# A change to a kernel

A Trainium2 kernel in Tile for eight cores. Each change is traced through the code before it is run; then its result is given, and at the end why.

## The inputs

From the reference program:

~~~python
kernel_name = 'mk_adj_preln_d4_adj_128_13c5c0'
~~~

The reference program's inputs, by name, type and shape, before any split over the cores:

~~~text
x: bfloat16 [32, 512, 128]
adj: bfloat16 [512, 512]
L0_gnn_others_weight: bfloat16 [128, 128]
L0_gnn_self_weight: bfloat16 [128, 128]
L0_gnn_att_weight: bfloat16 [256, 1]
L1_gnn_Wp: bfloat16 [128, 128]
L1_gnn_bp: bfloat16 [128]
L1_gnn_a_src: bfloat16 [128]
L1_gnn_a_dst: bfloat16 [128]
L1_gnn_gat_g: bfloat16 [128]
L1_gnn_gat_b: bfloat16 [128]
L1_gnn_eps: bfloat16 [1]
L1_gnn_W1: bfloat16 [128, 128]
L1_gnn_b1: bfloat16 [128]
L1_gnn_mlp_g: bfloat16 [128]
L1_gnn_mlp_b: bfloat16 [128]
L1_gnn_W2: bfloat16 [128, 128]
L1_gnn_b2: bfloat16 [128]
L2_gnn_W: bfloat16 [128, 128]
L2_gnn_a: bfloat16 [256, 1]
L2_gnn_bias: bfloat16 [128]
L3_gnn_W: bfloat16 [2, 128, 128]
L3_gnn_e: bfloat16 [1, 256]
L3_gnn_bias: bfloat16 [128]
~~~

## The kernel

This version passes the check below. Parts that the changes do not touch are left out, as marked.

~~~python
import concourse.bass as bass
from concourse import mybir
from concourse.libnrt import PhysicalAddress, get_dma_mask_from_physical, logical_to_physical_core_id
ACT = mybir.ActivationFunctionType
OP = mybir.AluOpType
BF = mybir.dt.bfloat16
F32 = mybir.dt.float32
NB = 4
CL = 28.0
WARM = 0
def input_shard_spec():
    return {"x": (("core_a", "core_b", "hbm"), None, None)}
def kernel(tc, ins, outs):
    nc = tc.nc
    V, S, G, PE, SP = nc.vector, nc.scalar, nc.gpsimd, nc.tensor, nc.sync
    ins = {k: v[tuple(slice(None) for _ in v.shape)] for k, v in ins.items()}
    out = outs[0][:, :, :]
    with (
        tc.sbuf_pool(name="cst", bufs=1) as cst,
        tc.sbuf_pool(name="big", bufs=1) as big,
        tc.sbuf_pool(name="wk", bufs=1) as wk,
        tc.psum_pool(name="pbg", bufs=2) as pbg,
    ):
        cur = [0]
        def ps(name):
            return pbg.tile([128, 4, 128], F32, name=name, tag=f"pb{cur[0]}")
        def pt(name):
            return pbg.tile([128, 4, 128], BF, name=name, tag=f"pb{cur[0]}")
        def sm(name):
            return pbg.tile([128, 128], F32, name=name, tag=f"pb{cur[0]}")
        def tmp(shape, dt, name, tag):
            return wk.tile(shape, dt, name=name, tag=tag[1:] if tag[0] == "@" else f"{tag}_{cur[0]}")
        S.preload_act_table_set("natural_log_exp_and_others")
        ones = cst.tile([128, 128], BF, name="ones")
        G.memset(ones[:], 1.0)
        idn = cst.tile([128, 128], BF, name="idn")
        G.affine_select(out=idn[:], in_=ones[:], pattern=[[-1, 128]], compare_op=OP.is_equal, fill=0.0, base=0, channel_multiplier=1)
        col = lambda n: ins[n].rearrange("(o u) -> o u", u=1)
        row = lambda n: ins[n].rearrange("(u f) -> u f", u=1)
        X = [big.tile([128, 4, 128], BF, name=f"x{b}") for b in range(NB)]
        def load_x(b):
            SP.dma_start(out=X[b][:].rearrange("p (a c) f -> p a (c f)", a=2),
                         in_=ins["x"][b].rearrange("(a p c) f -> p a (c f)", a=2, c=2))
        av = cst.tile([128, 6], BF, name="av")
        adj = big.tile([128, 4, 512], BF, name="adj")
        wo, wp, wg, w1, wsf, w2 = (cst.tile([128, 128], BF, name=n) for n in ("wo", "wp", "wg", "w1", "wsf", "w2"))
        w3 = cst.tile([128, 2, 128], BF, name="w3")
        cols = cst.tile([128, 7], BF, name="cols")
        rw1 = cst.tile([1, 128], BF, name="rw1")
        rw3 = cst.tile([2, 128], BF, name="rw3")
        ecol = cst.tile([128, 3], BF, name="ecol")
        load_x(0)
        S.dma_start(out=wo[:], in_=ins["L0_gnn_others_weight"])
        S.dma_start(out=av[:, 0:2], in_=ins["L0_gnn_att_weight"].rearrange("(h o) u -> o (h u)", h=2))
        SP.dma_start(out=adj[:].rearrange("p (a c) j -> p a (c j)", a=2),
                     in_=ins["adj"].rearrange("(a p c) j -> p a (c j)", a=2, c=2))
        load_x(1)
        S.dma_start(out=wp[:], in_=ins["L1_gnn_Wp"])
        S.dma_start(out=wg[:], in_=ins["L2_gnn_W"])
        G.dma_start(out=av[:, 2:3], in_=col("L1_gnn_a_src"))
        G.dma_start(out=av[:, 3:4], in_=col("L1_gnn_a_dst"))
        G.dma_start(out=cols[:, 0:1], in_=col("L1_gnn_bp"))
        G.dma_start(out=av[:, 4:6], in_=ins["L2_gnn_a"].rearrange("(h o) u -> o (h u)", h=2))
        load_x(2)
        SP.dma_start(out=wsf[:], in_=ins["L0_gnn_self_weight"])
        load_x(3)
        SP.dma_start(out=w1[:], in_=ins["L1_gnn_W1"])
        for i, n in ((4, "L1_gnn_gat_g"), (5, "L1_gnn_gat_b"), (6, "L1_gnn_b1")):
            G.dma_start(out=cols[:, i:i + 1], in_=col(n))
        for i, n in ((1, "L1_gnn_mlp_g"), (2, "L1_gnn_mlp_b")):
            SP.dma_start(out=cols[:, i:i + 1], in_=col(n))
        SP.dma_start(out=cols[:, 3:4], in_=col("L1_gnn_eps").to_broadcast([128, 1]))
        bcol = cst.tile([128, 1], BF, name="bcol")
        SP.dma_start(out=bcol[:], in_=col("L2_gnn_bias"))
        SP.dma_start(out=w2[:], in_=ins["L1_gnn_W2"])
        SP.dma_start(out=rw1[:], in_=row("L1_gnn_b2"))
        SP.dma_start(out=ecol[:, 0:2], in_=ins["L3_gnn_e"].rearrange("u (h t) -> t (u h)", h=2))
        SP.dma_start(out=ecol[:, 2:3], in_=ins["L3_gnn_e"][0:1, 255:256].to_broadcast([128, 1]))
        SP.dma_start(out=w3[:], in_=ins["L3_gnn_W"].rearrange("k f g -> f k g"))
        V.memset(rw3[:], -1.0)
        SP.dma_start(out=rw3[0:1, :], in_=row("L3_gnn_bias"))
        epst = cst.tile([128, 1], F32, name="epst")
        V.memset(epst[:], 1e-5)
        tiny = cst.tile([128, 1], F32, name="tiny")
        V.memset(tiny[:], 1e-36)
        neg1 = cst.tile([128, 1], F32, name="neg1")
        V.memset(neg1[:], -1.0)
        ones5 = cst.tile([128, 512], BF, name="ones5")
        V.memset(ones5[:], 1.0)
        sel = cst.tile([128, 16], BF, name="sel")
        V.memset(sel[:], 0.0)
        cen = cst.tile([128, 128], BF, name="cen")
        V.tensor_scalar(cen[:], idn[:], -1.0 / 128, None, OP.add)
        def nat(tile3, t):
            a, c = t // 2, t % 2
            return tile3[:, 256 * a:256 * a + 256].rearrange("p (q c) -> p q c", c=2)[:, :, c]
        def ts(t):
            return slice(t * 128, t * 128 + 128)
        def flat(t):
            return t[:].rearrange("p a b -> p (a b)")
        MN = big.tile([128, 4, 512], BF, name="MN")
        MT = big.tile([128, 4, 512], BF, name="MT")
        A2 = big.tile([128, 4, 512], BF, name="A2")
        deg2 = cst.tile([128, 4], F32, name="deg2")
        we = cst.tile([128, 2, 4], BF, name="we")
        wpc = cst.tile([128, 128], BF, name="wpc")
        w1c = cst.tile([128, 128], BF, name="w1c")
        bd4 = cst.tile([4, 4, 128], BF, name="bd4")
        cf = cst.tile([128, 9], F32, name="cf")
        whi = cst.tile([128, 2, 3], BF, name="whi")
        wlo = cst.tile([128, 2, 3], BF, name="wlo")
        cadd = cst.tile([128, 3, 4], F32, name="cadd")
        def setup_scores0():
            pw = pt("pw0")
            PE.transpose(pw[:, 0, :], wo[:], idn[:])
            woT = cst.tile([128, 128], BF, name="woT")
# ... lines 117 to 119 left out
            wv = cst.tile([128, 3], F32, name="wv0")
            V.tensor_copy(out=wv[:, 1:3], in_=psw[:, 0:2])
            V.tensor_tensor(out=wv[:, 0:1], in0=wv[:, 1:2], in1=wv[:, 2:3], op=OP.add)
            h0 = cst.tile([128, 3], BF, name="h0")
            V.tensor_copy(out=h0[:], in_=wv[:])
            l0 = cst.tile([128, 3], BF, name="l0")
            V.tensor_tensor(out=l0[:], in0=wv[:], in1=h0[:], op=OP.subtract)
            for k, src in ((0, h0), (1, l0)):
                V.tensor_copy(out=we[:, :, k:k + 1], in_=src[:, 0:1].unsqueeze(1).to_broadcast([128, 2, 1]))
                V.tensor_copy(out=we[:, :, 2 + k], in_=src[:, 1:3])
        def setup_masks():
            V.tensor_scalar(MN[:], adj[:], 0.0, None, OP.is_gt)
            yield
            for kt in range(4):
                if kt:
                    yield
                pm = pt("pm")
                for it in range(4):
                    PE.transpose(pm[:, it, :], nat(MN[:, it, :], kt), idn[:])
                S.copy(out=MT[:, kt, :], in_=flat(pm))
            yield
            pd2 = sm("pd2")
            for kt in range(4):
                for it in (2, 3):
                    PE.matmul(pd2[:, kt:kt + 1], nat(MN[:, it, :], kt), ones[:, 0:1], start=(it == 2), stop=(it == 3))
            V.tensor_scalar(deg2[:], pd2[:, 0:4], 1e-5, None, OP.max)
        def setup_rest():
            wT = cst.tile([128, 3, 128], BF, name="wT")
            pw = pt("pw")
            for i, w in enumerate((wp, wg, w1)):
                PE.transpose(pw[:, i, :], w[:], idn[:])
            V.tensor_copy(out=wT[:], in_=pw[:, 0:3, :])
            bpb = cst.tile([128, 128], BF, name="bpb")
# ... lines 153 to 160 left out
            ws = cst.tile([128, 3, 3], F32, name="ws")
            pv3 = psw[:, 0:6].rearrange("p (g k) -> p g k", k=2)
            for k, (src, f) in enumerate(((0, -0.8), (1, 0.2), (1, 0.8))):
                V.tensor_scalar(ws[:, :, k], pv3[:, :, src], f, None, OP.mult)
            V.tensor_copy(out=whi[:], in_=ws[:, 0:2, :])
            V.tensor_tensor(out=wlo[:], in0=ws[:, 0:2, :], in1=whi[:], op=OP.subtract)
            V.tensor_copy(out=cadd[:], in_=ws[:, 2, :].unsqueeze(2).to_broadcast([128, 3, 4]))
            pc = ps("pcw")
            PE.matmul(pc[:, 0, :], wT[:, 0, :], cen[:], start=True, stop=True)
# ... lines 170 to 183 left out
        ef = cst.tile([128, 2], F32, name="ef")
        de = cst.tile([128, 2], F32, name="de")
        ecol32 = cst.tile([128, 1], F32, name="ecol32")
        chk = cst.tile([128, 8], F32, name="chk")
        def setup_ef():
            V.tensor_copy(out=ecol32[:], in_=ecol[:, 2:3])
            V.tensor_scalar(de[:], ecol[:, 0:2], ecol[:, 2:3], None, OP.subtract)
            V.tensor_scalar(ef[:], de[:], 40.0, -40.0, OP.min, OP.max)
            S.activation(ef[:], ef[:], ACT.Exp)
        dev = big.tile([128, 4, 512], BF, name="dev")
        def setup_checks():
            pd = sm("pdall")
            for g, f in enumerate((lambda k, t: MT[:, k, ts(t)], lambda k, t: nat(MN[:, k, :], t), lambda k, t: dev[:, k, ts(t)])):
                for t in range(4):
                    for k in range(4):
                        PE.matmul(pd[:, 8 * g + t:8 * g + t + 1], f(k, t), ones[:, 0:1], start=(k == 0), stop=(k == 3))
            V.tensor_reduce(out=chk[:, 0:2], in_=pd[:, 0:16].rearrange("p (g t) -> p g t", g=2)[:, :, 0:4], op=OP.min, axis=AX)
            V.tensor_reduce(out=chk[:, 2:3], in_=pd[:, 16:20], op=OP.max, axis=AX)
            V.tensor_reduce(out=chk[:, 3:4], in_=de[:], op=OP.max, axis=AX, apply_absolute_value=True)
            V.tensor_scalar(chk[:, 0:2], chk[:, 0:2], 0.5, None, OP.is_lt)
            V.tensor_scalar(chk[:, 2:3], chk[:, 2:3], 1e-12, None, OP.is_gt)
            V.tensor_scalar(chk[:, 3:4], chk[:, 3:4], 40.0, None, OP.is_gt)
        def flag():
            V.tensor_reduce(out=chk[:, 4:5], in_=SC[:].rearrange("p b k -> p (b k)"), op=OP.max, axis=AX, apply_absolute_value=True)
            V.tensor_reduce(out=chk[:, 5:6], in_=UV[:].rearrange("p b l k -> p (b l k)"), op=OP.max, axis=AX, apply_absolute_value=True)
            V.tensor_scalar(chk[:, 4:5], chk[:, 4:5], 60.0, None, OP.is_gt)
            V.tensor_scalar(chk[:, 5:6], chk[:, 5:6], 24.0, None, OP.is_gt)
            c16 = cst.tile([128, 1], BF, name="c16")
            V.tensor_reduce(out=c16[:], in_=chk[:, 0:6], op=OP.max, axis=AX)
            pf = sm("pflag")
            PE.matmul(pf[0:1, 0:1], c16[:], ones[:, 0:1], start=True, stop=True)
            fl = cst.tile([1, 1], mybir.dt.int32, name="fl")
            V.tensor_scalar(fl[:], pf[0:1, 0:1], 1.0, None, OP.min)
            return fl
        def setup_a2():
            G.tensor_copy(out=A2[:], in_=MT[:])
            for t in range(4):
                V.scalar_tensor_tensor(A2[:, t, ts(t)], idn[:], cf[:, 2:3], MT[:, t, ts(t)], OP.mult, OP.add)
        SC = big.tile([128, NB, 6], F32, name="SC")
        UV = big.tile([128, NB, 2, 12], F32, name="UV")
        def keep_warm(tile, n=1):
            if slow_now[0]:
                return
            for _ in range(n):
                PE.matmul(flat(tile), idn[:], flat(MT)[:, 0:512], start=True, stop=True)
        slow_now = [False]
        def spread(col, name):
            rb = ps(name)
            for t in range(4):
                PE.matmul(rb[:, t, :], col[:, t:t + 1].to_broadcast([128, 128]), idn[:], start=True, stop=True)
            return rb
        def square_sums(sq):
            ss = sm("ss")
            for t in range(4):
                PE.matmul(ss[:, t:t + 1], sq[:, ts(t)], ones[:, 0:1], start=True, stop=True)
            return ss
# ... lines 240 to 253 left out
        def inv_std(ss, eps):
            rs = tmp([128, 4], F32, name="rs", tag="rs")
            S.activation(rs[:], ss[:, 0:4], ACT.Ln, scale=1.0 / 128, bias=eps[:])
            rs16 = tmp([128, 4], BF, name="rs16", tag="rs16")
            S.activation(rs16[:], rs[:], ACT.Exp, scale=-0.5)
            return rs16
        AX = mybir.AxisListType.X
        FILL = 9e15
        def softmax_rows(sc, mask, name):
            pen = tmp([128, 512], F32, name="pen", tag="pen")
            dims = dict(a=2, c=2) if len(mask.shape) == 4 else None
            view = (lambda t: t[:].rearrange("p (a c q) -> p a c q", **dims)) if dims else (lambda t: t[:])
            V.tensor_scalar(view(pen), mask, FILL, -FILL, OP.mult, OP.add)
            V.tensor_tensor(out=view(sc), in0=view(sc), in1=mask, op=OP.mult)
# ... lines 268 to 275 left out
        def spread2(col, n, name):
            hi = tmp([128, 4], BF, name="hi", tag="hi")
            lo = tmp([128, 4], BF, name="lo", tag="lo")
            V.tensor_copy(out=hi[:, 0:n], in_=col)
            V.tensor_tensor(out=lo[:, 0:n], in0=col, in1=hi[:, 0:n], op=OP.subtract)
            rb = ps(name)
            for t in range(n):
                PE.matmul(rb[:, t, :], hi[:, t:t + 1].to_broadcast([128, 128]), idn[:], start=True, stop=False)
                PE.matmul(rb[:, t, :], lo[:, t:t + 1].to_broadcast([128, 128]), idn[:], start=False, stop=True)
            out_ = tmp([128, 4, 128], F32, name="spr", tag="spr")
            V.tensor_copy(out=out_[:], in_=rb[:])
            return out_
        def slow_layer0(XT, hT, sc0):
# ... lines 289 to 296 left out
            E = tmp([128, 4, 512], BF, name="E", tag="E")
# ... lines 298 to 315 left out
        def slow_attention(ph, uvr, rs, weighted):
# ... lines 317 to 319 left out
            hp = tmp([128, 4, 128], BF, name="hp", tag="hp")
            V.tensor_tensor(out=hp[:], in0=ph[:], in1=rs[:].unsqueeze(2).to_broadcast([128, 4, 128]), op=OP.mult)
            vB = spread2(uv2[:, 1, :], 4, "vB")
            E = tmp([128, 4, 512], BF, name="E", tag="E")
            qv = lambda t, it: t[:, it, :].rearrange("p (a q c) -> p a c q", a=2, c=2)
            for it in range(4):
                sc = tmp([128, 512], F32, name="sc", tag="sc")
# ... lines 327 to 329 left out
                W = tmp([128, 512], BF, name="W", tag="W")
# ... lines 331 to 343 left out
        def layer0(b, slow=False):
# ... lines 345 to 348 left out
            XT = tmp([128, 512], BF, name="XT", tag="XT")
            S.copy(out=XT[:], in_=flat(pT))
            yield
            xr, lv = yield from fstats(XT)
# ... lines 353 to 357 left out
            hT = tmp([128, 512], BF, name="hT", tag="hT")
            r4 = lambda t: t[:].rearrange("f (a c) p -> f a c p", a=2)
            marks[b] = V.tensor_tensor(out=hT[:].rearrange("f (a p c) -> f a c p", a=2, c=2), in0=r4(rb), in1=r4(xr), op=OP.mult).ins
            yield
# ... lines 362 to 392 left out
            z = tmp([128, 2, 4], F32, name="z", tag="z")
            qb = p32[:, 4:6].unsqueeze(1).to_broadcast([128, 2, 2])
            V.tensor_tensor(out=z[:, 0, :].rearrange("p (a c) -> p a c", a=2), in0=deg2[:].rearrange("p (a c) -> p a c", a=2),
                            in1=qb, op=OP.mult)
# ... lines 397 to 402 left out
            g2 = tmp([128, 4, 128], BF, name="g2", tag="g2")
            V.tensor_tensor(out=g1[:], in0=pho[:], in1=z[:, 0, :].unsqueeze(2).to_broadcast([128, 4, 128]), op=OP.mult)
            for t in range(4):
                S.activation(g2[:, t, :], pho[:, t, :], ACT.Copy, scale=z[:, 1, t:t + 1])
            yield
            pa = ps("pa")
            for h in range(2):
                for it in range(2):
                    for k in range(2):
                        PE.matmul(pa[:, 2 * h + it, :], MT[:, 2 * h + k, ts(it)], g1[:, 2 * h + k, :], start=(k == 0), stop=(k == 1))
            yield
            y0 = tmp([128, 2, 128], BF, name="y0", tag="y0")
            for it in range(2):
                S.activation(y0[:, it, :], pa[:, it, :], ACT.Copy, scale=p32[:, 2 * it:2 * it + 1])
            for it in range(2):
                V.scalar_tensor_tensor(y0[:, it, :], pa[:, 2 + it, :], p32[:, 2 * it + 1:2 * it + 2], y0[:, it, :], OP.mult, OP.add)
            yield
            px = ps("px")
# ... lines 421 to 429 left out
            x1 = tmp([128, 512], BF, name="x1", tag="x1")
            S.copy(out=x1[:], in_=flat(px))
            yield
            return x1
        def attention(xT, w, biased, li, uv, slow=False, last=False):
# ... lines 435 to 450 left out
            V.tensor_tensor(out=uvr[:], in0=pv[:, 0:12].rearrange("p (k t) -> p k t", k=3),
                            in1=rs[:].unsqueeze(1).to_broadcast([128, 3, 4]), op=OP.mult)
            if biased:
                V.tensor_tensor(out=uvr[:], in0=uvr[:], in1=cadd[:], op=OP.add)
# ... lines 455 to 463 left out
            V.tensor_scalar(uv, flat(uvr), CL, -CL, OP.min, OP.max)
            if last:
                with tc.high_priority():
                    flags.append(flag())
            yield
            r16 = tmp([128, 4], BF, name="r16", tag="r16")
# ... lines 470 to 480 left out
            r = tmp([128, 512], BF, name="r", tag="r")
            S.copy(out=r[:], in_=flat(prb))
            rd = tmp([128, 4], F32, name="rd", tag="rd")
            V.tensor_tensor(out=rd[:], in0=rs[:], in1=dg[:, 0, :], op=OP.mult)
            d16 = tmp([128, 4], BF, name="d16", tag="d16")
            V.tensor_copy(out=d16[:], in_=dg[:, 0, :])
            hp = tmp([128, 4, 128], BF, name="hp", tag="hp")
            V.tensor_tensor(out=hp[:], in0=ph[:], in1=rd[:].unsqueeze(2).to_broadcast([128, 4, 128]), op=OP.mult)
            yield
            E = tmp([128, 4, 512], BF, name="E", tag="E")
            for t in (3, 0, 1, 2):
                V.tensor_scalar(E[:, t, :], r[:], dg[:, 1, t:t + 1], None, OP.max)
                eng = G if t == 3 else V
                eng.tensor_tensor(out=E[:, t, :], in0=E[:, t, :], in1=MT[:, t, :], op=OP.mult)
            yield
            po = ps("po")
            keep_warm(po, WARM)
            pz = sm("pzz")
            for n, jt in enumerate((0, 1, 3, 2)):
                for it in range(4):
                    PE.matmul(pz[:, it:it + 1], E[:, jt, ts(it)], d16[:, jt:jt + 1], start=(n == 0 and it == 0), stop=(n == 3), skip_group_check=True)
                PE.matmul(flat(po), hp[:, jt, :], E[:, jt, :], start=(n == 0), stop=(n == 3))
            yield
            return po, pz
        def layer1(b, x1, slow=False):
# ... lines 506 to 511 left out
            if slow:
                V.memset(z2[:], 1.28e-3)
            else:
                S.activation(z2[:], pz[:, 0:4], ACT.Square, scale=1.28e-3 ** 0.5)
            yield
# ... lines 517 to 534 left out
            gw = tmp([128, 4, 128], BF, name="gw", tag="gw")
            S.copy(out=gw[:], in_=pg[:])
            yield
            pzz = ps("pz1")
# ... lines 539 to 566 left out
        def layer2(b, x2, slow=False):
            po, pz = yield from attention(x2, wg, False, 1, UV[:, b, 1, :], slow, b == NB - 1 and not slow)
            oc = tmp([128, 512], BF, name="oc", tag="og")
            S.copy(out=oc[:], in_=flat(po))
            rz16 = tmp([128, 4], BF, name="rz16", tag="rz16")
            if slow:
                V.memset(rz16[:], 1.0)
            else:
                rz = tmp([128, 4], F32, name="rz", tag="rz")
                S.activation(rz[:], pz[:, 0:4], ACT.Ln, bias=tiny[:])
                S.activation(rz16[:], rz[:], ACT.Exp, scale=-1.0)
            yield
            rb = spread(rz16, "rb")
            yield
            y = tmp([128, 512], BF, name="y", tag="y")
            V.tensor_tensor(out=y[:], in0=flat(rb), in1=oc[:], op=OP.mult)
            m = tmp([128, 512], BF, name="m", tag="m")
            S.activation(m[:], y[:], ACT.Relu, scale=-1.0, bias=cf[:, 6:7])
            S.activation(m[:], m[:], ACT.Exp, scale=-1.0)
            V.tensor_scalar(y[:], y[:], cf[:, 7:8], 0.0, OP.add, OP.max)
            V.tensor_tensor(out=y[:], in0=y[:], in1=x2[:], op=OP.add)
            yield
            x3 = tmp([128, 512], BF, name="x3", tag="x3")
            V.tensor_tensor(out=x3[:], in0=y[:], in1=m[:], op=OP.add)
            yield
            return x3
        AT = big.tile([128, 4, 512], BF, name="AT")
        DB = big.tile([128, 4, 128], BF, name="DB")
        ec = {}
        def build_a3():
            sl = cst.tile([128, 2, 128], BF, name="sl")
            G.affine_select(out=sl[:, 0, :], in_=ones[:], pattern=[[1, 128]], compare_op=OP.is_gt, fill=0.0, base=0, channel_multiplier=-1)
            G.affine_select(out=sl[:, 1, :], in_=ones[:], pattern=[[1, 128]], compare_op=OP.is_ge, fill=0.0, base=0, channel_multiplier=-1)
            iot = cst.tile([128, 256], F32, name="iot")
            G.iota(iot[:], pattern=[[1, 256]], base=0, channel_multiplier=0, allow_small_or_imprecise_dtypes=True)
            tcol = cst.tile([128, 2], F32, name="tcol")
            G.iota(tcol[:], pattern=[[128, 2]], base=1, channel_multiplier=1, allow_small_or_imprecise_dtypes=True)
            upc = big.tile([128, 4, 512], BF, name="upc")
            for t in range(4):
                G.affine_select(out=upc[:, t, :], in_=ones5[:], pattern=[[1, 512]], compare_op=OP.is_ge, fill=0.0,
                                base=-(256 * (t // 2) + t % 2), channel_multiplier=-2)
            ec.update(sl=sl, iot=iot, tcol=tcol, upc=upc)
            yield
            Lm = big.tile([128, 2, 512], BF, name="Lm")
            degc = cst.tile([128, 2], F32, name="degc")
            for it in range(2):
                pc = ps("pc")
                for kt in range(4):
                    PE.matmul(flat(pc), MT[:, kt, ts(it)], upc[:, kt, :], start=(kt == 0), stop=(kt == 3))
                V.scalar_tensor_tensor(Lm[:, it, :], flat(pc), 256.0, MN[:, it, :], OP.min, OP.mult)
                V.tensor_scalar(degc[:, it:it + 1], pc[:, 3, 127:128], 256.0, None, OP.min)
                yield
            deg16 = cst.tile([128, 2], BF, name="deg16")
            V.tensor_copy(out=deg16[:], in_=degc[:])
            yield
            po = sm("poff")
            for t in range(2):
                for t2 in range(2):
                    PE.matmul(po[:, t:t + 1], sl[:, 1 if t2 < t else 0, :], deg16[:, t2:t2 + 1], start=(t2 == 0), stop=(t2 == 1))
            yield
            off = cst.tile([128, 2], F32, name="off")
            inc = cst.tile([128, 2], F32, name="inc")
            off16 = cst.tile([128, 2], BF, name="off16")
            V.tensor_scalar(off[:], po[:, 0:2], 256.0, None, OP.min)
            V.tensor_tensor(out=inc[:], in0=off[:], in1=degc[:], op=OP.add)
            V.tensor_copy(out=off16[:], in_=off[:])
            RT = big.tile([128, 2, 256], BF, name="RT")
            for it in range(2):
                V.tensor_scalar(RT[:, it, :], iot[:], off[:, it:it + 1], None, OP.is_ge)
                V.scalar_tensor_tensor(RT[:, it, :], iot[:], inc[:, it:it + 1], RT[:, it, :], OP.is_lt, OP.mult)
            yield
            pof = sm("pof")
            for h in range(2):
                for it in range(2):
                    PE.matmul(pof[:, h:h + 1], RT[:, it, ts(h)], off16[:, it:it + 1], start=(it == 0), stop=(it == 1))
            yield
            tgt = cst.tile([128, 2], F32, name="tgt")
            V.tensor_tensor(out=tgt[:], in0=tcol[:], in1=pof[:, 0:2], op=OP.subtract)
            CC = big.tile([128, 2, 512], BF, name="CC")
            R1 = big.tile([128, 2, 2, 256], BF, name="R1")
            pr = pt("pr")
            for h in range(2):
                for it in range(2):
                    PE.transpose(pr[:, 2 * h + it, :], RT[:, it, ts(h)], idn[:])
            for h in range(2):
                yield
                pgm = ps("pgm")
                for it in range(2):
                    PE.matmul(flat(pgm), RT[:, it, ts(h)], Lm[:, it, :], start=(it == 0), stop=(it == 1))
                V.tensor_scalar(CC[:, h, :], flat(pgm), tgt[:, h:h + 1], None, OP.is_equal)
                prf = pr[:, 2 * h:2 * h + 2, :].rearrange("p a b -> p (a b)")
                V.tensor_scalar(R1[:, h, 0, :], prf, ef[:, h:h + 1], None, OP.mult)
                S.activation(R1[:, h, 1, :], prf, ACT.Copy, scale=-1.0)
            ATr = big.tile([128, 4, 256], BF, name="ATr")
            for j2 in range(2):
                yield
                pe = ps("pe")
                for j in range(2):
                    for h in range(2):
                        for k in range(2):
                            PE.matmul(pe[:, 2 * j:2 * j + 2, :].rearrange("p a b -> p (a b)"), nat(CC[:, h, :], 2 * j2 + j), R1[:, h, k, :],
                                      start=(h == 0 and k == 0), stop=(h == 1 and k == 1))
                V.tensor_tensor(out=ATr[:, 2 * j2:2 * j2 + 2, :], in0=pe[:].rearrange("p (j a) b -> p j (a b)", j=2),
                                in1=MT[:, 2 * j2:2 * j2 + 2, 0:256], op=OP.add)
            yield
            pzb = sm("pzb")
            for it in range(4):
                for jt in range(4):
                    lhs = ATr[:, jt, ts(it)] if it < 2 else MT[:, jt, ts(it)]
                    PE.matmul(pzb[:, it:it + 1], lhs, ones[:, 0:1], start=(jt == 0), stop=(jt == 3))
            rz = cst.tile([128, 4], F32, name="rz3")
            V.tensor_scalar(rz[:], pzb[:, 0:4], 1e-30, None, OP.max)
            V.reciprocal(out=rz[:], in_=rz[:])
            rz16 = cst.tile([128, 4], BF, name="rz163")
            V.tensor_copy(out=rz16[:], in_=rz[:])
            yield
            prz = spread(rz16, "prz")
            rzb = big.tile([128, 512], BF, name="rzb")
            S.copy(out=rzb[:], in_=flat(prz))
            yield
            for h, src in ((0, ATr[:]), (1, MT[:, :, 256:512])):
                V.tensor_tensor(out=AT[:, :, 256 * h:256 * h + 256], in0=src,
                                in1=rzb[:, 256 * h:256 * h + 256].unsqueeze(1).to_broadcast([128, 4, 256]), op=OP.mult)
            for t in range(4):
                G.tensor_tensor(out=DB[:, t, :], in0=AT[:, t, ts(t)], in1=idn[:], op=OP.mult)
            for t in range(4):
                G.tensor_tensor(out=AT[:, t, ts(t)], in0=AT[:, t, ts(t)], in1=DB[:, t, :], op=OP.subtract)
        def slow_a3():
            for kt in range(4):
                pm = pt("pms")
                for it in range(4):
                    PE.transpose(pm[:, it, :], nat(adj[:, it, :], kt), idn[:])
                V.tensor_copy(out=A2[:, kt, :], in_=flat(pm))
                V.scalar_tensor_tensor(A2[:, kt, ts(kt)], idn[:], cf[:, 2:3], A2[:, kt, ts(kt)], OP.mult, OP.add)
                yield
            Lm = tmp([128, 4, 512], BF, name="Lms", tag="@E_1")
            dg = tmp([128, 4, 4], F32, name="dgs", tag="dgs")
            d16 = tmp([128, 2, 4], BF, name="d16s", tag="d16s")
            for it in range(4):
                pc = ps("pcs")
                for kt in range(4):
                    PE.matmul(flat(pc), MT[:, kt, ts(it)], ec["upc"][:, kt, :], start=(kt == 0), stop=(kt == 3))
                V.scalar_tensor_tensor(Lm[:, it, :], flat(pc), 256.0, MN[:, it, :], OP.min, OP.mult)
                V.tensor_scalar(dg[:, 0, it:it + 1], pc[:, 3, 127:128], 256.0, None, OP.min)
                yield
            V.tensor_copy(out=d16[:, 0, :], in_=dg[:, 0, :])
            po = sm("poffs")
            for t in range(4):
                a, c = t // 2, t % 2
                src = [(ones[:], t2) for t2 in range(4) if t2 // 2 < a]
                src += [(ec["sl"][:, 1 if t2 % 2 < c else 0, :], t2) for t2 in range(4) if t2 // 2 == a]
                for n, (m, t2) in enumerate(src):
                    PE.matmul(po[:, t:t + 1], m, d16[:, 0, t2:t2 + 1], start=(n == 0), stop=(n == len(src) - 1))
            V.tensor_scalar(dg[:, 1, :], po[:, 0:4], 256.0, None, OP.min)
            V.tensor_tensor(out=dg[:, 2, :], in0=dg[:, 1, :], in1=dg[:, 0, :], op=OP.add)
            V.tensor_copy(out=d16[:, 1, :], in_=dg[:, 1, :])
            yield
            RT = tmp([128, 4, 256], BF, name="RTs", tag="@E_2")
            for it in range(4):
                V.tensor_scalar(RT[:, it, :], ec["iot"][:], dg[:, 1, it:it + 1], None, OP.is_ge)
                V.scalar_tensor_tensor(RT[:, it, :], ec["iot"][:], dg[:, 2, it:it + 1], RT[:, it, :], OP.is_lt, OP.mult)
            pof = sm("pofs")
            for h in range(2):
                for it in range(4):
                    PE.matmul(pof[:, h:h + 1], RT[:, it, ts(h)], d16[:, 1, it:it + 1], start=(it == 0), stop=(it == 3))
            V.tensor_tensor(out=dg[:, 3, 0:2], in0=ec["tcol"][:], in1=pof[:, 0:2], op=OP.subtract)
            yield
            CC = tmp([128, 2, 512], BF, name="CCs", tag="@E_3")
            RS = tmp([128, 2, 2, 512], BF, name="RSs", tag="E")
            de = tmp([128, 4], F32, name="des", tag="mx")
            dh = tmp([128, 4], BF, name="dhs", tag="hi")
            V.tensor_scalar(de[:, 0:2], ecol[:, 0:2], ecol[:, 2:3], None, OP.subtract)
            V.tensor_copy(out=dh[:, 0:2], in_=de[:, 0:2])
            V.tensor_tensor(out=de[:, 2:4], in0=de[:, 0:2], in1=dh[:, 0:2], op=OP.subtract)
            for h in range(2):
                pg = ps("pgms")
                for it in range(4):
                    PE.matmul(flat(pg), RT[:, it, ts(h)], Lm[:, it, :], start=(it == 0), stop=(it == 3))
                V.tensor_scalar(CC[:, h, :], flat(pg), dg[:, 3, h:h + 1], None, OP.is_equal)
                pr = pt("prs")
                for it in range(4):
                    PE.transpose(pr[:, it, :], RT[:, it, ts(h)], idn[:])
                V.tensor_scalar(RS[:, h, 0, :], flat(pr), de[:, h:h + 1], None, OP.mult)
                V.tensor_scalar(RS[:, h, 1, :], flat(pr), de[:, 2 + h:3 + h], None, OP.mult)
                yield
            for it in range(4):
                pe = ps("pes")
                for n in range(4):
                    PE.matmul(flat(pe), RS[:, n // 2, n % 2, ts(it)], CC[:, n // 2, :], start=(n == 0), stop=(n == 3))
                sc = tmp([128, 512], F32, name="sc", tag="sc")
                V.tensor_scalar(sc[:], flat(pe), ecol32[:, 0:1], None, OP.add)
                rz = softmax_rows(sc, MN[:, it, :], "a3")
                W = tmp([128, 512], BF, name="W", tag="W")
                V.tensor_scalar(W[:], sc[:], rz, None, OP.mult)
                pw = pt("pws")
                for jt in range(4):
                    PE.transpose(pw[:, jt, :], nat(W, jt), idn[:])
                V.tensor_copy(out=AT[:, :, ts(it)], in_=pw[:])
                V.tensor_tensor(out=DB[:, it, :], in0=AT[:, it, ts(it)], in1=idn[:], op=OP.mult)
                V.tensor_tensor(out=AT[:, it, ts(it)], in0=AT[:, it, ts(it)], in1=DB[:, it, :], op=OP.subtract)
                yield
        def layer3(x3, y):
            xr, lv = yield from fstats(x3)
            rs = tmp([128, 4], F32, name="rs", tag="rs")
            S.activation(rs[:], lv[:], ACT.Exp, scale=-0.5)
            gs = []
            for k in range(2):
                pgk = ps("pg3")
                for t in range(4):
                    PE.matmul(pgk[:, t, :], xr[:, t, :], w3[:, k, :], start=True, stop=True)
                gk = tmp([128, 4, 128], BF, name=f"gk{k}", tag=f"gk{k}")
                V.tensor_tensor(out=gk[:], in0=pgk[:], in1=rs[:].unsqueeze(2).to_broadcast([128, 4, 128]), op=OP.mult)
                gs.append(gk)
                yield
            py = ps("py")
            PE.matmul(py[:], ones[0:2, :], rw3[:].unsqueeze(1).to_broadcast([2, 4, 128]), start=True, stop=False, skip_group_check=True)
            for it in range(4):
                PE.matmul(py[:, it, :], x3[:, ts(it)], idn[:], start=False, stop=False, skip_group_check=True)
                PE.matmul(py[:, it, :], DB[:, it, :], gs[0][:, it, :], start=False, stop=False, skip_group_check=True)
                for jt in range(4):
                    PE.matmul(py[:, it, :], AT[:, jt, ts(it)], gs[1][:, jt, :], start=False, stop=(jt == 3), skip_group_check=True)
            yield
            S.copy(out=y[:], in_=py[:])
        ov = out.rearrange("(r b) (a p c) f -> b a p r (c f)", b=NB, a=2, c=2)
        def run(b, slow=False):
            x1 = yield from layer0(b, slow)
            x2 = yield from layer1(b, x1, slow)
            x3 = yield from layer2(b, x2, slow)
            yield from layer3(x3, YS[b] if slow else Y[b])
        def send(b, y):
            every = EV[b]
            mine = y[:].rearrange("p a b -> p (a b)")
            for arm in tc.SwitchCoreId([mybir.EngineType.Pool]):
                first = arm.logical - arm.logical % 8
                phys = [logical_to_physical_core_id(first + r, arm.node_id_4, trn_type="TRN2") for r in range(8)]
                r = arm.logical % 8
                if r == 0:
                    total = sum(bin(get_dma_mask_from_physical(p, phys[0])).count("1") for p in phys[1:])
                    cc.wait_entry_barrier(synchronizes=[every[:]])
                    cc.wait_inc(cc.sems[b], total, acquire=[every[:]])
                else:
                    pa = PhysicalAddress.from_phys(phys[0], node_id=arm.node_id_4)
                    cc.remote_dma(every[:, r - 1, :], mine, remote_sem=cc.sems[b], pid=pa.pnc, routing_id=pa.rid,
                                  dma_engine_mask=get_dma_mask_from_physical(phys[r], phys[0]))
            for a in range(2):
                SP.dma_start(out=ov[b, a][:, 0:1], in_=y[:, 2 * a:2 * a + 2, :].rearrange("p a b -> p (a b)").unsqueeze(1))
                SP.dma_start(out=ov[b, a][:, 1:8], in_=every[:, :, 256 * a:256 * a + 256])
        SKEW = 4
        EV = []
        flags = []
        YS = [big.tile([128, 4, 128], BF, name=f"ys{b}") for b in range(NB)]
        marks = {}
        Y = [big.tile([128, 4, 128], BF, name=f"y{b}") for b in range(NB)]
        for b in range(NB):
            EV.append(big.tile([128, 7, 512], BF, name=f"every{b}"))
        def prep():
            yield from setup_masks()
            yield
            setup_scores0()
            while 0 not in marks:
                yield
            with tc.issue_after(marks[0]):
                setup_rest()
                setup_ef()
            yield
            setup_a2()
            yield
            for k in range(4):
                G.tensor_tensor(out=dev[:, k, :], in0=adj[:, k, :], in1=MN[:, k, :], op=OP.subtract)
                G.tensor_tensor(out=dev[:, k, :], in0=dev[:, k, :], in1=dev[:, k, :], op=OP.mult)
            for _ in range(10):
                yield
            yield from build_a3()
            setup_checks()
        gens = [(SKEW * b, run(b), b) for b in range(NB)] + [(0, prep(), 3)]
        a4 = ins["adj"].rearrange("(p c) j -> p c j", c=4)
        for b in range(NB):
            SP.dma_start(out=EV[b][:, 0:4, :], in_=a4)
            SP.dma_start(out=EV[b][:, 4:7, :], in_=a4[:, 0:3, :])
        with tc.collective(replica_groups=[list(range(8))], shared_outs=[e[:] for e in EV], sems=NB) as cc:
            step = 0
            while gens:
                for item in list(gens):
                    if step >= item[0]:
                        cur[0] = item[2]
                        try:
                            next(item[1])
                        except StopIteration:
                            gens.remove(item)
                step += 1
            (fl,) = flags
            ET = mybir.EngineType
            bad = nc.values_load(fl[0:1, 0:1], engines=[ET.PE, ET.Activation, ET.DVE], min_val=0, max_val=1)
            cur[0] = 0
            slow_now[0] = True
            with tc.If(bad > 0):
                for g in [slow_a3()] + [run(b, True) for b in range(NB)]:
                    for _ in g:
                        pass
            bad_p = nc.values_load(fl[0:1, 0:1], engines=[ET.Pool], min_val=0, max_val=1)
            with tc.If(bad_p > 0):
                for b in range(NB):
                    G.tensor_copy(out=Y[b][:], in_=YS[b][:])
            for b in range(NB):
                send(b, Y[b])
~~~

## The check

Each version is built for the chip and then run in the instruction-level simulator with its race detector on. The run must end, and the outputs must be finite and agree with the reference within bounds. A version can fail by a data race, a semaphore race, a deadlock, NaN or inf, wrong values, a read of memory that it has not written, or a refusal by the build. The simulator fills memory that was never written with NaN and refuses most reads of bytes that still belong to an earlier tile. Tile gives a tile its slot at its first write; tiles of one tag take their slots in the order in which the code first writes them, while other ready work may be reordered; a deadlock over slots is found when the kernel is built.

## Change 1, to the kernel above

~~~diff
--- before.py
+++ after.py
@@ -785,17 +785,21 @@
                 PE.matmul(py[:, it, :], DB[:, it, :], gs[0][:, it, :], start=False, stop=False, skip_group_check=True)
                 for jt in range(4):
                     PE.matmul(py[:, it, :], AT[:, jt, ts(it)], gs[1][:, jt, :], start=False, stop=(jt == 3), skip_group_check=True)
-            yield
-            S.copy(out=y[:], in_=py[:])
+                if len(y) == 2 and it == 1:
+                    S.copy(out=y[0][:], in_=py[:, 0:2, :])
+            yield
+            if len(y) == 2:
+                S.copy(out=y[1][:], in_=py[:, 2:4, :])
+            else:
+                S.copy(out=y[0][:], in_=py[:])
         ov = out.rearrange("(r b) (a p c) f -> b a p r (c f)", b=NB, a=2, c=2)
         def run(b, slow=False):
             x1 = yield from layer0(b, slow)
             x2 = yield from layer1(b, x1, slow)
             x3 = yield from layer2(b, x2, slow)
             yield from layer3(x3, YS[b] if slow else Y[b])
-        def send(b, y):
-            every = EV[b]
-            mine = y[:].rearrange("p a b -> p (a b)")
+        def send(b, lo, y, every, sem, last):
+            n = y.shape[1]
             for arm in tc.SwitchCoreId([mybir.EngineType.Pool]):
                 first = arm.logical - arm.logical % 8
                 phys = [logical_to_physical_core_id(first + r, arm.node_id_4, trn_type="TRN2") for r in range(8)]
@@ -803,22 +807,23 @@
                 if r == 0:
                     total = sum(bin(get_dma_mask_from_physical(p, phys[0])).count("1") for p in phys[1:])
                     cc.wait_entry_barrier(synchronizes=[every[:]])
-                    cc.wait_inc(cc.sems[b], total, acquire=[every[:]])
+                    cc.wait_inc(sem, total, acquire=[every[:]])
                 else:
                     pa = PhysicalAddress.from_phys(phys[0], node_id=arm.node_id_4)
-                    cc.remote_dma(every[:, r - 1, :], mine, remote_sem=cc.sems[b], pid=pa.pnc, routing_id=pa.rid,
+                    cc.remote_dma(every[:, r - 1, :], flat(y), remote_sem=sem, pid=pa.pnc, routing_id=pa.rid,
                                   dma_engine_mask=get_dma_mask_from_physical(phys[r], phys[0]))
-            for a in range(2):
-                SP.dma_start(out=ov[b, a][:, 0:1], in_=y[:, 2 * a:2 * a + 2, :].rearrange("p a b -> p (a b)").unsqueeze(1))
-                SP.dma_start(out=ov[b, a][:, 1:8], in_=every[:, :, 256 * a:256 * a + 256])
+            for a in range(n // 2):
+                (S if last else SP).dma_start(out=ov[b, lo // 2 + a][:, 0:1],
+                                              in_=y[:, 2 * a:2 * a + 2, :].rearrange("p a b -> p (a b)").unsqueeze(1))
+            for a in range(n // 2):
+                SP.dma_start(out=ov[b, lo // 2 + a][:, 1:8], in_=every[:, :, 256 * a:256 * a + 256])
         SKEW = 4
-        EV = []
+        parts = lambda b: ((0, 2), (2, 2)) if b == NB - 1 else ((0, 4),)
         flags = []
-        YS = [big.tile([128, 4, 128], BF, name=f"ys{b}") for b in range(NB)]
+        YS = [[big.tile([128, n, 128], BF, name=f"ys{b}") for _, n in parts(b)] for b in range(NB)]
         marks = {}
-        Y = [big.tile([128, 4, 128], BF, name=f"y{b}") for b in range(NB)]
-        for b in range(NB):
-            EV.append(big.tile([128, 7, 512], BF, name=f"every{b}"))
+        Y = [[big.tile([128, n, 128], BF, name=f"y{b}") for _, n in parts(b)] for b in range(NB)]
+        EV = [[big.tile([128, 7, 128 * n], BF, name=f"every{b}") for _, n in parts(b)] for b in range(NB)]
         def prep():
             yield from setup_masks()
             yield
@@ -841,9 +846,11 @@
         gens = [(SKEW * b, run(b), b) for b in range(NB)] + [(0, prep(), 3)]
         a4 = ins["adj"].rearrange("(p c) j -> p c j", c=4)
         for b in range(NB):
-            SP.dma_start(out=EV[b][:, 0:4, :], in_=a4)
-            SP.dma_start(out=EV[b][:, 4:7, :], in_=a4[:, 0:3, :])
-        with tc.collective(replica_groups=[list(range(8))], shared_outs=[e[:] for e in EV], sems=NB) as cc:
+            for e in EV[b]:
+                w = e.shape[2]
+                SP.dma_start(out=e[:, 0:4, :], in_=a4[:, :, 0:w])
+                SP.dma_start(out=e[:, 4:7, :], in_=a4[:, 0:3, 0:w])
+        with tc.collective(replica_groups=[list(range(8))], shared_outs=[e[:] for ev in EV for e in ev], sems=NB + 1) as cc:
             step = 0
             while gens:
                 for item in list(gens):
@@ -866,6 +873,9 @@
             bad_p = nc.values_load(fl[0:1, 0:1], engines=[ET.Pool], min_val=0, max_val=1)
             with tc.If(bad_p > 0):
                 for b in range(NB):
-                    G.tensor_copy(out=Y[b][:], in_=YS[b][:])
+                    for y, ys in zip(Y[b], YS[b]):
+                        G.tensor_copy(out=y[:], in_=ys[:])
+            sems = list(cc.sems)
             for b in range(NB):
-                send(b, Y[b])
+                for i, (lo, _) in enumerate(parts(b)):
+                    send(b, lo, Y[b][i], EV[b][i], sems.pop(0), b == NB - 1)
~~~

### Trace

1. The diff, hunk by hunk.
   - `layer3`: `y` becomes a list of one or two tiles. With two, `y[0]` is copied from `py[:, 0:2, :]` inside the PE loop at `it == 1`, and `y[1]` from `py[:, 2:4, :]` after the yield. One PSUM bank of tag `pb{cur}`.
   - `send`: takes `lo`, one tile `y`, one `every`, one semaphore and `last`; the row stores of the last batch go on ACT.
   - Allocation: `parts(3)` is `((0, 2), (2, 2))`, other batches `((0, 4),)`. `YS`, `Y` and `EV` become lists of lists in pool `big` (bufs=1).
   - Preload of `EV`: two DMAs per tile, width `w`.
   - Collective: five shared outs, `sems=NB + 1`.
   - Tail: the repair copy zips tiles; the send loop pops five semaphores.

2. `layer3` in PSUM. `py` is [128, 4, 128] F32, 2048 bytes, exactly one bank. The first matmul has `start=True` over all 512 columns; everything later has `start=False`. At it=0 columns 0 to 127 receive x3, DB and four AT products; at it=1 columns 128 to 255 do. The early copy reads 0 to 255, both ended by `stop=(jt == 3)`. Does PE writing columns 256 to 511 collide with ACT reading the same bank? The two engines touch the same tile and bank, and Tile's bank tracking serialises such a pair, so it=2 waits for the copy. The Trainium skill's PSUM page allows a synchronised read in the middle of an accumulation group, and an ACT read changes no written-bits. The accumulation of it=2 and 3 therefore still adds onto the bias. Closed.

3. List handling. `run` passes `Y[b]` or `YS[b]`. For b=0, `len(y)` is 1, so the else arm copies the whole `py` to `y[0]`, [128, 4, 128]. For b=3 each destination is [128, 2, 128], matching the half bank. The slow path takes the same arms with `YS[3]`. Shapes agree.

4. `send` indices. For b=0: n=4, lo=0, a=0 and 1, giving `ov[0, 0]` and `ov[0, 1]` with columns 0:256 and 256:512, as before. For b=3, first part: n=2, lo=0, a=0, `ov[3, 0]`. Second part: lo=2, `ov[3, 1]`, slice `every[:, :, 0:256]`. `flat(y)` is 256 wide and `every[:, r - 1, :]` is 256 wide. All eight row blocks of each half are written once. The ACT-issued plain copies from SBUF to DRAM are legal HWDGE.

5. Semaphores. Five sends pop five entries; `list(cc.sems)` has NB+1 = 5. Each send uses one semaphore for both increment and `cc.wait_inc(sem, total, ...)`, so no increment from another part can meet a wait. The order of shared outs, b=0, 1, 2, 3a, 3b, matches the pop order. Closed.

6. Preload. For width 512 the source is all of `a4`. For width 256, `a4[:, :, 0:256]` fills slots 0 to 3 and `a4[:, 0:3, 0:256]` fills 4 to 6. Every byte of each tile is named.

7. Tile slots in `big`. The new lines read `big.tile([128, n, 128], BF, name=f"y{b}") for _, n in parts(b)`, and likewise `ys{b}` and `every{b}`. At b=3 the comprehension runs twice and `n` does not enter the name: two tiles called `y3`, two called `ys3`, two called `every3`. No `tag` is given. Which tag do they get?
   Tile's default tag is the tile's name, and tiles of one tag share `bufs` slots. The kernel agrees that the name separates them: the earlier `Y` came from one comprehension, and four simultaneously live tiles in a bufs=1 pool worked with names y0 to y3. Code that does want sharing passes `tag=` explicitly, as `tmp` and `ps` do.
   So each pair shares one slot, since `big` has `bufs=1`.

8. The trip with one slot, for `every3`. Call the tiles e0 and e1, each 7 * 256 * 2 = 3584 bytes per partition. The preload loop at b=3 first writes e0 with `SP.dma_start(out=e[:, 0:4, :], ...)`; e0 takes the slot. It next writes e1, which needs the same slot, so it waits for the release of e0. That release depends on every accessor of e0, among them the preload, the collective's `shared_outs`, the barrier in `send(3, 0, ...)`, and the store `in_=every[:, :, 256 * a:256 * a + 256]`.
   Those uses lie inside `with tc.collective(... shared_outs=[e[:] for ev in EV for e in ev] ...)`, which names both e0 and e1 at entry. The collective needs e1 written, e1 needs e0 released, and e0 is released only after uses within the collective. That is a cycle.

9. The same for `y3`, independent of how the collective treats its list. `S.copy(out=y[0][:], ...)` takes the slot. `S.copy(out=y[1][:], ...)` must wait until `Y[3][0]` is released, after `send(3, 0, Y[3][0], ...)`. Before that send stands `with tc.If(bad_p > 0)`, one scheduling unit, where `for y, ys in zip(Y[b], YS[b])` writes both halves. The If needs `Y[3][1]` to hold its slot, while `Y[3][0]` stays alive until the send after it. Neither can proceed.
   `ys3` is similar: `YS[3][1]` is first written in the slow If, and `YS[3][0]` is still read in the later Pool If. Its write waits inside a block that must finish before that reader.

10. Could this be stale data instead? Tile gives the slot only on release, so it would stop at allocation rather than overwrite a live tile. Space is no issue, since the pair needs no more than the earlier single tile. The left-out lines of `attention`, `fstats` and the others do not name these tiles.

11. Weighing. PSUM, shapes, indices, semaphore counts and preload all close. The repeated names at b=3 in a one-slot pool do not: they form slot waits that hold on every schedule, and slot deadlocks are found when the kernel is built. The forecast is a deadlock at build. The remaining doubt is whether an untagged tile with a repeated name might be given a slot of its own.

Verdict before the run: it deadlocks (chance of passing: 12 in 100).

### Result

The version deadlocked.

~~~text
concourse.bass_interp.DeadlockException: Deadlock detected!
Tile ys3_195 (needed by I-4628, InstTensorCopy from kernel.py::792) is waiting for a slot of tag 'ys3' (without tag= or offset=, a tile's tag is its name) of pool 'big' (bufs=1); all of that tag's slots are held by ys3_194.
If the tiles on a line above must be live at the same time, raise bufs= for their tag or give some of them another tag.
Core 0, ins I-8724, BassTileRelease from test.py::544 deadlocked waiting for instruction I-4628, InstTensorCopy from kernel.py::792 to complete in instruction I-8724
Core 0 deadlocked waiting for tile slot ys3_195 (space=SB, bytes=65536, tag=Some("ys3_big_98")) in instruction I-4628
~~~

## Trying a fix

Step 9 found it, from the tags in step 7: `ys3_195` is `YS[3][1]`, written by the `y[1]` copy at line 792 (I-4628), while `ys3_194`, `YS[3][0]`, holds the one slot. The 65536 bytes are 128 * 2 * 128 * 2. `y3` and `every3` repeat the slip.

~~~diff
--- before.py
+++ after.py
@@ -821,8 +821,8 @@
         parts = lambda b: ((0, 2), (2, 2)) if b == NB - 1 else ((0, 4),)
         flags = []
-        YS = [[big.tile([128, n, 128], BF, name=f"ys{b}") for _, n in parts(b)] for b in range(NB)]
+        YS = [[big.tile([128, n, 128], BF, name=f"ys{b}_{lo}") for lo, n in parts(b)] for b in range(NB)]
         marks = {}
-        Y = [[big.tile([128, n, 128], BF, name=f"y{b}") for _, n in parts(b)] for b in range(NB)]
-        EV = [[big.tile([128, 7, 128 * n], BF, name=f"every{b}") for _, n in parts(b)] for b in range(NB)]
+        Y = [[big.tile([128, n, 128], BF, name=f"y{b}_{lo}") for lo, n in parts(b)] for b in range(NB)]
+        EV = [[big.tile([128, 7, 128 * n], BF, name=f"every{b}_{lo}") for lo, n in parts(b)] for b in range(NB)]
         def prep():
             yield from setup_masks()
~~~

With `lo` in the name, each half of batch 3 has its own tag and slot, so no write waits for its sibling. Each pair of halves takes the bytes of the former single tile: 512 + 512 for `y3` and `ys3`, 3584 + 3584 for `every3`, so space matches the passing kernel. The remaining risk is a fault the deadlock hid, in the early read of `py` or the fifth semaphore; both counts close on paper. Chance of passing: 88 in 100.

The patched version passed the check.

The run confirms that the renamed tiles build and pass; the patched version was not run on a chip. The patch cures the fault for the check and gives up no part of change 1. The early read of `py` and the fifth semaphore pass as they stand. One run tested all three renames together, so those of `y3` and `every3` are not proven necessary. A distinct `tag=` on the same lines would serve too.

## Why change 1 failed

The message itself states the rule: without tag= or offset= "a tile's tag is its name". Tiles of one tag share the pool's `bufs` slots, and `big` has one. Two tiles of one name in `big`, without `tag=` or `offset=`, that must be live together therefore never both get a slot here. Before the change each batch had one `ys{b}`, one `y{b}` and one `every{b}`, so no name repeated.

On a chip. The build stops while the instructions are being ordered, so no program exists and nothing reaches a chip.

The trace in hindsight. Step 1 says too much of the row stores of the last batch: only the stores of `y` to `[:, 0:1]` go on ACT, while the stores of `every` to `[:, 1:8]` stay on SP. A clause of step 8 is false: it says of all the listed uses of e0 that they "lie inside" the `with tc.collective(...)` block, but the preload loop is printed before it. The forecast does not turn on either. Step 7 decided it, and step 9's last paragraph gives the pair in the message.

Step 8's "The collective needs e1 written" was a guess about the builder. Its `every3` cycle and step 9's `y3` cycle are not named by the message, and the patched version has neither repeated name, so no run tests either alone.

The result settles the doubt in step 11: in `big`, with `bufs=1`, a tile with a repeated name and no `tag=` or `offset=` gets no slot of its own.

To carry over. When a change splits one tile into several, count the pieces that get the same tag; without `tag=` or `offset=` the tag is the name. Pieces of one tag share its `bufs` slots, so if more of them must be live together than there are slots, the build deadlocks. A distinct name or tag for each piece, or more `bufs`, avoids that; pieces that are live one after another may share.
